# A change to a kernel

A Trainium2 kernel in raw Bass. Each change is traced through the code before it is run; then its result is given, and at the end why.

## The inputs

From the reference program:

~~~python
kernel_name = 'mk_hybrid_d1_jaxref_r8_55ced4'
~~~

The reference program's inputs, by name, type and shape:

~~~text
L0_attn_a_x: float32 [8, 256, 256]
L0_attn_a_nu_log: float32 [32]
L0_attn_a_theta_log: float32 [32]
L0_attn_a_B_re: float32 [32, 256]
L0_attn_a_B_im: float32 [32, 256]
L0_attn_a_C_re: float32 [256, 32]
L0_attn_a_C_im: float32 [256, 32]
L0_attn_a_D: float32 [256]
L0_attn_b_Wq: float32 [256, 256]
L0_attn_b_bq: float32 [256]
L0_attn_b_Wk: float32 [256, 256]
L0_attn_b_bk: float32 [256]
L0_attn_b_Wv: float32 [256, 256]
L0_attn_b_bv: float32 [256]
L0_attn_b_Wo: float32 [256, 256]
L0_attn_b_bo: float32 [256]
L0_ffn_W_up: float32 [1024, 256]
L0_ffn_W_gate: float32 [1024, 256]
L0_ffn_W_down: float32 [256, 1024]
~~~

## The kernel

This version passes the check below. Parts that the changes do not touch are left out, as marked.

~~~python
import concourse.bass as bass
from concourse import mybir
from contextlib import ExitStack
def hybrid_block_kernel(nc, x, nu, theta, b_re, b_im, c_re, c_im, dvec,
                        wq, bq, wk, bk, wv, bv, wo, bo, w_up, w_gate, w_down, out):
    F32, F16, BF16, I32 = mybir.dt.float32, mybir.dt.float16, mybir.dt.bfloat16, mybir.dt.int32
    ALU, ACT, AX = mybir.AluOpType, mybir.ActivationFunctionType, mybir.AxisListType
    P = 128
    B, T, D = x.shape
    TT = T // P
    KD = D // P
    FE = w_up.shape[1]
    NE = FE // P
    H = 16
    HD = D // H
    HT = P // HD
    NST = b_re.shape[1]
    HG = 4
    NG = H // HG
    SLOT = HG * T + HG * P
    CR = 6 * HD
    LN_EPS, Q_EPS = 1e-5, 1e-8
    UP = 2.0 ** 11
    KHID = 0.25 / (UP * UP)
    NEG = -1.0e30
    ROUND = 12582912.0
    ROUND16 = 192.0
    TWO_PI = 6.283185
    Q_PART = (0, 1, 2, 0, 0, 1)
    K_PART = (0, 1, 0, 1, 2, 0)
    NORM_SCALE = (1.0, UP, 1.0, UP)
    ctx = ExitStack()
    with ctx:
        def sb(name, shape, dt):
            return ctx.enter_context(nc.sbuf_tensor(name, shape, dt))
        def sem(name):
            return ctx.enter_context(nc.semaphore(name))
        wu_q = sb("wu_q", [P, KD, FE], F16)
        wg_q = sb("wg_q", [P, KD, FE], F16)
# ... lines 40 to 69 left out
        k_tanh = sb("k_tanh", [P, 1], F32)
# ... lines 71 to 81 left out
        x3 = sb("x3", [P, TT, D], F32)
# ... lines 83 to 91 left out
        hT_lo = {n: sb(f"h{n}T_lo", [P, KD, T], F16) for n in (1, 3)}
        rec = sb("rec", [P, 4, T], F32)
        rec_o = sb("rec_o", [P, T], F32)
        th = sb("th", [P, 3, T], F32)
        up1 = sb("up1", [P, 2, T], F32)
        hid = sb("hid", [P, 2, 2, T], F32)
        hid_hi = sb("hid_hi", [P, NE, T], F16)
        hid_lo = sb("hid_lo", [P, NE, T], F16)
        qk = sb("qk", [P, 2 * KD, T], F32)
        qk_r = sb("qk_r", [P, 2 * KD, T], F32)
        parts = sb("parts", [P, 3, 2 * KD, T], BF16)
        q_st = sb("q_st", [P, H, T], BF16)
        k_st = sb("k_st", [P, H, T], BF16)
# ... lines 105 to 114 left out
        scratch = nc.dram_tensor("qk_parts", (2, 3, P, KD, T), BF16, kind="Internal").ap()
        ffn_ps = [ctx.enter_context(nc.psum_tensor(f"ffn_ps{n}", [P, 2, T], F32)) for n in range(3)]
        att_ps = ctx.enter_context(nc.psum_tensor("att_ps", [P, 3, 512], F32))
        att_side = ctx.enter_context(nc.psum_tensor("att_side", [P, 512], F32))
        ffn_side = ctx.enter_context(nc.psum_tensor("ffn_side", [P, 512], F32))
# ... lines 120 to 153 left out
        s_ug = [sem(f"up_gate{f}_done") for f in range(2)]
        s_th = [sem(f"tanh{f}_done") for f in range(2)]
        s_up1 = [sem(f"gated_up{f}_ready") for f in range(2)]
        s_hid = [sem(f"hidden{f}_ready") for f in range(2)]
        s_hhi = [sem(f"hidden{f}_high_ready") for f in range(2)]
        s_hlo = [sem(f"hidden{f}_low_ready") for f in range(2)]
# ... lines 160 to 164 left out
        s_qkb = sem("biased_q_and_k_ready")
        s_p0, s_r1, s_p1, s_p2 = sem("part0_ready"), sem("rest1_ready"), sem("part1_ready"), sem("part2_ready")
# ... lines 167 to 187 left out
        s_out = sem("out_written")
        def runs(part):
            starts = [c for c in range(len(part)) if c == 0 or part[c] != part[c - 1] + 1]
            return [(c, e - c) for c, e in zip(starts, starts[1:] + [len(part)])]
        N2 = 2 * NG
        ST = 16 * (len(runs(Q_PART)) + len(runs(K_PART)))
# ... lines 194 to 208 left out
        def settled(eng):
            eng.nop(nofuse=True)
        block = ctx.enter_context(nc.Block())
        @block.sync
        def _(sp):
# ... lines 214 to 218 left out
            for dst, src in small[:13]:
                sp.dma_start(dst, src).then_inc(s_w, 16)
            for m, w in enumerate((w_up, w_gate, w_down)):
                sp.dma_start(w_f[m][:, :].rearrange("p (k e) -> p k e", e=w.shape[1]),
                             w.rearrange("(k p) e -> p k e", p=P)).then_inc(s_wf[m], 16)
            for dst, src in small[13:]:
                sp.dma_start(dst, src).then_inc(s_w, 16)
            def load_x(q):
                sp.wait_ge(s_xd, q * TT)
                sp.wait_ge(s_h[0], q)
                sp.dma_start(xin[:, :, :], x_v[q]).then_inc(s_x, 16)
            def write_parts(q):
                sp.wait_ge(s_p2, q + 1)
                for m in range(2):
                    sp.dma_start(scratch[m].rearrange("a p k t -> p a k t"),
                                 parts[:, :, m * KD:(m + 1) * KD, :]).then_inc(s_sw, 16)
            def stacks(q):
                sp.wait_ge(s_sw, q * 32 + 32)
                for m, stack, part in ((0, q_st, Q_PART), (1, k_st, K_PART)):
                    rows = scratch[m].rearrange("a (i g) k t -> (a i) (g k t)", g=HT)
                    for c, n in runs(part):
                        sp.dma_start(stack[c * HD:(c + n) * HD].rearrange("i h t -> i (h t)"),
                                     rows[part[c] * HD:(part[c] + n) * HD]).then_inc(s_st, 16)
            def max_rows(q):
                sp.wait_ge(s_ms, q + 1)
                for a in range(3):
                    sp.dma_start(q_st[CR + a:CR + a + 1], nmax_t[a * H:(a + 1) * H]).then_inc(s_mr, 16)
            def store(q):
                sp.wait_ge(s_res[1], q + 1)
                sp.dma_start(o_v[q], x4[:, :, :]).then_inc(s_out, 16)
            def trip(b, att=True, qkv=True, load=True, ffn=True):
                if load:
                    load_x(b + 3)
                if att:
                    max_rows(b)
                if qkv:
                    write_parts(b + 1)
                if qkv:
                    if att:
                        sp.wait_ge(s_lt, b * N2 + N2)
                        settled(sp)
                    stacks(b + 1)
                if ffn:
                    store(b - 1)
                    sp.wait_ge(s_out, b * 16)
                    settled(sp)
# ... lines 265 to 274 left out
        def _(pool):
            g = nc.gpsimd
            n = [0]
            def link(ins):
                n[0] += 1
                ins.then_inc(s_pprep, 1)
                pool.wait_ge(s_pprep, n[0])
# ... lines 282 to 287 left out
            g.tensor_copy(steps[:, :], steps_i[:, :]).then_inc(s_const, 1)
            def norm_rstd(n_, q):
                pool.wait_ge(s_mv[n_], q + 1)
                settled(pool)
                g.tensor_scalar(vs[:, n_], mv[:, n_, :, 1], LN_EPS, NORM_SCALE[n_] ** -2,
                                ALU.add, ALU.mult).then_inc(s_vs[n_], 1)
                pool.wait_ge(s_vs[n_], q + 1)
                g.tensor_tensor(rstd[:, n_], vs[:, n_], expo[:, 0:1].to_broadcast([P, TT]),
                                ALU.pow).then_inc(s_rstd[n_], 1)
            def skip(q):
                pool.wait_ge(s_h[0], q + 1)
                for t in range(TT):
                    g.tensor_tensor(xd[:, t], h[0][:, t], d_b[:, :], ALU.mult).then_inc(s_dh, 1)
                for t in range(TT):
                    pool.wait_ge(s_dh, q * TT + t + 1)
                    g.tensor_tensor(xd[:, t], xd[:, t], xin[:, t], ALU.add).then_inc(s_xd, 1)
            def hidden_low(f, q, u):
                pool.wait_ge(s_hhi[f], q * (NE // 2) + u + 1)
                g.tensor_tensor(hid_lo[:, 2 * u:2 * u + 2], hid[:, u % 2], hid_hi[:, 2 * u:2 * u + 2],
                                ALU.subtract).then_inc(s_hlo[f], 1)
            def add_bias(q, first):
                pool.wait_ge(s_res[0], q + 1)
                if not first:
                    pool.wait_ge(s_x3, q)
                for t in range(TT):
                    ins = g.tensor_tensor(x2b[:, t], x2[:, t], bo_b[:, :], ALU.add)
                ins.then_inc(s_xbo, 1)
            def mask(q, k):
                v = pexp[:, k % 2]
                for m, blocks in enumerate((v[:, 0:HG * T].rearrange("p (h q) -> p h q", h=HG)[:, :, 0:P],
                                            v[:, HG * T:SLOT].rearrange("p (h q) -> p h q", h=HG))):
                    pool.wait_ge(s_exp, q * N2 + 2 * k + m + 1)
                    settled(pool)
                    g.affine_select(out=blocks, in_=blocks, compare_op=ALU.is_ge, fill=0.0, base=0,
                                    pattern=[[0, HG], [1, P]], channel_multiplier=-1).then_inc(s_msk, 1)
# ... lines 323 to 335 left out
            g.memset(k_st[:, :, :], 1.0).then_inc(s_const, 1)
            norm_rstd(1, 0)
            norm_rstd(0, 1)
            hidden_low(0, 0, 0)
            hidden_low(0, 0, 1)
            def trip(b, att=True, qkv=True, rec=True, load=True, ffn=True):
                if att:
                    add_bias(b, first=not ffn)
                if qkv:
                    hidden_low(0, b + 1, 2)
                    hidden_low(0, b + 1, 3)
                if rec:
                    skip(b + 2)
                if qkv:
                    norm_rstd(2, b + 1)
                if rec:
                    norm_rstd(1, b + 2)
                if ffn:
                    hidden_low(1, b - 1, 0)
                if att:
                    mask(b, 0)
                    mask(b, 1)
                if ffn:
                    hidden_low(1, b - 1, 1)
                if att:
                    mask(b, 2)
                if load:
                    norm_rstd(0, b + 3)
                if att:
                    mask(b, 3)
                if ffn:
                    hidden_low(1, b - 1, 2)
                    hidden_low(1, b - 1, 3)
                if rec:
                    hidden_low(0, b + 2, 0)
                if att:
                    norm_rstd(3, b)
                if rec:
                    hidden_low(0, b + 2, 1)
            trip(-1, att=False, ffn=False)
            trip(0, ffn=False)
            with nc.gpsimd.Fori(1, B - 3) as b:
                trip(b)
            trip(B - 3, load=False)
            trip(B - 2, load=False, rec=False)
            trip(B - 1, load=False, rec=False, qkv=False)
            for u in range(NE // 2):
                hidden_low(1, B - 1, u)
        @block.scalar
        def _(act):
            a = nc.scalar
            def copy_hT(n, q):
                act.wait_ge(s_tr[n], q + 1)
                dst = hT[n] if n in hT else hT_hi[n]
                a.copy(dst[:, :, :], side[n][:, :].rearrange("p (k t) -> p k t", k=KD)).then_inc(s_hi[n], 1)
            def tanh(f, q, e):
                act.wait_ge(s_ug[f], q * NE + e + 1)
                if e >= 3:
                    act.wait_ge(s_up1[f], q * NE + e - 2)
                a.activation(th[:, e % 3], ffn_ps[e % 3][:, 0], ACT.Tanh, scale=k_tanh[:, 0:1]).then_inc(s_th[f], 1)
            def high(f, q, u):
                act.wait_ge(s_hid[f], q * NE + 2 * u + 2)
                a.copy(hid_hi[:, 2 * u:2 * u + 2], hid[:, u % 2]).then_inc(s_hhi[f], 1)
            def swiglu(f, q, es):
                for e in es:
                    tanh(f, q, e)
                    if e % 2 == 1 and e >= 3:
                        high(f, q, e // 2 - 1)
            def biased(q, m):
                act.wait_ge(s_qk, q * 2 + m + 1)
                for t in range(KD):
                    ins = a.activation(qk[:, m * KD + t], att_ps[:, m, t * T:(t + 1) * T], ACT.Identity,
                                       bias=(bq4, bk_c)[m][:, t:t + 1], scale=(HD ** -0.5, 1.0)[m])
                ins.then_inc(s_qkb, 1)
            def part0(q):
                act.wait_ge(s_qkb, q * 2 + 2)
                a.copy(parts[:, 0], qk[:, :, :]).then_inc(s_p0, 1)
            def part1(q):
                act.wait_ge(s_r1, q + 1)
                a.copy(parts[:, 1], qk_r[:, :, :]).then_inc(s_p1, 1)
            def max_turned(q):
                act.wait_ge(s_mt, q + 1)
                a.copy(nmax_t[:, :], att_side[0:3 * H, 0:P].bitcast(BF16)).then_inc(s_ms, 1)
            def exp(q, k):
                if k >= 2:
                    act.wait_ge(s_pv, q * NG + k - 1)
                for m, (c0, c1, src) in enumerate((
                        (0, HG * T, att_ps[:, 0:2, :].rearrange("p a b -> p (a b)")),
                        (HG * T, SLOT, att_ps[:, 2, :]))):
                    act.wait_ge(s_lt, q * N2 + 2 * k + m + 1)
                    a.activation(pexp[:, k % 2, c0:c1], src, ACT.Exp).then_inc(s_exp, 1)
            def copy_heads(q, half):
                act.wait_ge(s_pv, q * NG + 2 * half + 2)
                a.copy(uT[:, half], att_side[:, :]).then_inc(s_uc, 1)
            def copy_oT(q):
                act.wait_ge(s_ot, q + 1)
                a.copy(oT[:, :, :], att_ps[:, 2, :].rearrange("p (k t) -> p k t", k=KD)).then_inc(s_oT, 1)
            act.wait_ge(s_nu, 32)
            a.activation(col[:, 0:1], nu_c[:, :], ACT.Exp)
            a.activation(col[:, 1:2], th_c[:, :], ACT.Exp).then_inc(s_theta, 1)
            act.wait_ge(s_mag, 1)
            a.activation(col[:, 3:4], col[:, 2:3], ACT.Exp).then_inc(s_theta, 1)
            act.wait_ge(s_phase, 1)
            a.activation(sin_t[:, :], turn[:, 0], ACT.Sin, scale=TWO_PI)
            a.activation(cos_t[:, :], turn[:, 1], ACT.Sin, scale=TWO_PI).then_inc(s_sin, 1)
            copy_hT(0, 0)
            for m in range(3):
                act.wait_ge(s_wf[m], 16)
                if m:
                    act.wait_ge(s_abs, m)
                a.activation(absw[:, :], w_f[m][:, :], ACT.Abs, accum_out=wsum[:, m:m + 1]).then_inc(s_abs, 1)
            act.wait_ge(s_w, 16 * len(small))
            a.activation(bq4[:, :], bq_c[:, :], ACT.Copy, scale=HD ** -0.5).then_inc(s_bq, 1)
            act.wait_ge(s_bq, 1)
            copy_hT(1, 0)
            act.wait_ge(s_tab, 1)
            swiglu(0, 0, range(6))
            def trip(b, att=True, qkv=True, rec=True, ffn=True):
                if rec:
                    copy_hT(0, b + 2)
                if qkv:
                    swiglu(0, b + 1, (6, 7))
                    high(0, b + 1, 3)
                if ffn:
                    copy_hT(3, b - 1)
                    swiglu(1, b - 1, (0, 1))
                if qkv:
                    copy_hT(2, b + 1)
                if ffn:
                    swiglu(1, b - 1, (2,))
                if att:
                    max_turned(b)
                if qkv:
                    biased(b + 1, 0)
                    biased(b + 1, 1)
                if ffn:
                    swiglu(1, b - 1, (3,))
                if qkv:
                    part0(b + 1)
                if att:
                    exp(b, 0)
                if ffn:
                    swiglu(1, b - 1, (4,))
                if att:
                    exp(b, 1)
                if rec:
                    copy_hT(1, b + 2)
                if qkv:
                    part1(b + 1)
                if ffn:
                    swiglu(1, b - 1, (5,))
                if att:
                    exp(b, 2)
                    copy_heads(b, 0)
                if ffn:
                    swiglu(1, b - 1, (6,))
                if att:
                    exp(b, 3)
                if ffn:
                    swiglu(1, b - 1, (7,))
                if att:
                    copy_heads(b, 1)
                if ffn:
                    high(1, b - 1, 3)
                if rec:
                    swiglu(0, b + 2, (0,))
                if att:
                    copy_oT(b)
                if rec:
                    swiglu(0, b + 2, (1, 2))
                    if ffn:
                        act.wait_ge(s_dn[1], b)
                    swiglu(0, b + 2, (3, 4, 5))
            trip(-1, att=False, ffn=False)
            trip(0, ffn=False)
            with nc.scalar.Fori(1, B - 2) as b:
                trip(b)
            trip(B - 2, rec=False)
            trip(B - 1, rec=False, qkv=False)
            copy_hT(3, B - 1)
            swiglu(1, B - 1, range(NE))
            high(1, B - 1, NE // 2 - 1)
        @block.vector
        def _(dve):
            v = nc.vector
            n = [0]
            def link(ins):
                n[0] += 1
                ins.then_inc(s_prep, 1)
                dve.wait_ge(s_prep, n[0])
            def moments(m, q, src):
                for t in range(TT):
                    ins = v.bn_stats(stats[:, m, t], src[:, t])
                ins.then_inc(s_st0[m], 1)
                dve.wait_ge(s_st0[m], q + 1)
                settled(dve)
                for t in range(TT):
                    ins = v.bn_aggr(mv[:, m, t], stats[:, m, t])
                ins.then_inc(s_mv[m], 1)
            def normalise(m, q, src):
                dve.wait_ge(s_rstd[m], q + 1)
                for t in range(TT):
                    ins = v.tensor_scalar(h[m][:, t], src[:, t], mv[:, m, t, 0:1], rstd[:, m, t:t + 1],
                                          ALU.subtract, ALU.mult)
                ins.then_inc(s_h[m], 1)
            def low(m, q):
                dve.wait_ge(s_hi[m], q + 1)
                v.tensor_tensor(hT_lo[m][:, :, :], side[m][:, :].rearrange("p (k t) -> p k t", k=KD),
                                hT_hi[m][:, :, :], ALU.subtract).then_inc(s_lo[m], 1)
            def recurrence(q):
                dve.wait_ge(s_bu, q + 1)
                v.tensor_tensor(rec[:, 0], att_side[:, 0:T], rot_in[:, 0], ALU.mult)
                v.tensor_tensor(rec[:, 1], att_side[:, T:2 * T], rot_in[:, 1], ALU.mult).then_inc(s_rot, 1)
                dve.wait_ge(s_rot, q * 2 + 1)
                v.tensor_tensor(rec[:, 2], rec[:, 0], rec[:, 1], ALU.add).then_inc(s_rot, 1)
                dve.wait_ge(s_rot, q * 2 + 2)
                v.tensor_tensor_scan(rec[:, 3], decay[:, :], rec[:, 2], 0.0, ALU.mult, ALU.add).then_inc(s_rec, 1)
                dve.wait_ge(s_rec, q * 2 + 1)
                v.tensor_tensor(rec_o[:, :], rec[:, 3], rot_out[:, :], ALU.mult).then_inc(s_rec, 1)
            def residual1(q):
                dve.wait_ge(s_xd, q * TT + TT)
                dve.wait_ge(s_y, q + 1)
                v.tensor_tensor(x1[:, :, :].rearrange("p t d -> p (t d)"), att_side[:, :],
                                xd[:, :, :].rearrange("p t d -> p (t d)"), ALU.add).then_inc(s_x1, 1)
                dve.wait_ge(s_x1, q + 1)
            def hidden(f, q, es):
                for e in es:
                    dve.wait_ge(s_th[f], q * NE + e + 1)
                    if e >= 4 and e % 2 == 0:
                        dve.wait_ge(s_hlo[f], q * (NE // 2) + e // 2 - 1)
                    v.scalar_tensor_tensor(up1[:, e % 2], th[:, e % 3], 1.0, ffn_ps[e % 3][:, 0],
                                           ALU.add, ALU.mult).then_inc(s_up1[f], 1)
                    dve.wait_ge(s_up1[f], q * NE + e + 1)
                    v.scalar_tensor_tensor(hid[:, (e // 2) % 2, e % 2], up1[:, e % 2], KHID, ffn_ps[e % 3][:, 1],
                                           ALU.mult, ALU.mult).then_inc(s_hid[f], 1)
            def ffn_residual(f, q, src, dst):
                dve.wait_ge(s_dn[f], q + 1)
                v.scalar_tensor_tensor(dst[:, :, :].rearrange("p t d -> p (t d)"), ffn_side[:, :], k_down[:, 1:2],
                                       src[:, :, :].rearrange("p t d -> p (t d)"),
                                       ALU.mult, ALU.add).then_inc(s_res[f], 1)
            def take_v(q):
                dve.wait_ge(s_v, q + 1)
                for t in range(TT):
                    ins = v.tensor_tensor(v_s[:, t, :, 0:HD],
                                          att_ps[:, 2, t * D:(t + 1) * D].rearrange("p (h d) -> p h d", h=H),
                                          bv_b[:, :].rearrange("p (h d) -> p h d", h=H), ALU.add)
                ins.then_inc(s_vr, 1)
            def rest1(q):
                dve.wait_ge(s_p0, q + 1)
                v.tensor_tensor(qk_r[:, :, :], qk[:, :, :], parts[:, 0], ALU.subtract).then_inc(s_r1, 1)
            def part2(q):
                dve.wait_ge(s_p1, q + 1)
                v.tensor_tensor(parts[:, 2], qk_r[:, :, :], parts[:, 1], ALU.subtract).then_inc(s_p2, 1)
            def row_max(q, g):
                hs = slice(g * HG, (g + 1) * HG)
                dve.wait_ge(s_s, q * N2 + 2 * g + 1)
                v.tensor_reduce(nmax[:, 1, hs], att_ps[:, 0:2, :].rearrange("p a (h k) -> p (a h) k", k=T), AX.X,
                                ALU.max, negate=True).then_inc(s_max, 1)
                dve.wait_ge(s_s, q * N2 + 2 * g + 2)
                v.tensor_reduce(nmax[:, 0, hs], att_ps[:, 2, :].rearrange("p (h k) -> p h k", k=P), AX.X,
                                ALU.max, negate=True).then_inc(s_max, 1)
# ... lines 597 to 605 left out
            def normalise_heads(q, half):
# ... lines 607 to 614 left out
                ins.then_inc(s_on, 1)
            def residual3(q):
                dve.wait_ge(s_wo, q + 1)
                dve.wait_ge(s_xbo, q + 1)
                v.tensor_tensor(x3[:, :, :].rearrange("p t d -> p (t d)"), att_side[:, :],
                                x2b[:, :, :].rearrange("p t d -> p (t d)"), ALU.add).then_inc(s_x3, 1)
                dve.wait_ge(s_x3, q + 1)
            for s in range(2):
                v.memset(sgn[2 * NST * s:2 * NST * s + NST, :], 1.0)
                v.memset(sgn[2 * NST * s + NST:2 * NST * (s + 1), :], -1.0)
            dve.wait_ge(s_theta, 1)
            v.tensor_scalar(col[:, 2:3], col[:, 0:1], -1.0, -1.0, ALU.mult, ALU.add).then_inc(s_mag, 1)
            link(v.tensor_scalar(col[:, 6:7], col[:, 1:2], 0.15915494309189535, None, ALU.mult))
            link(v.tensor_scalar(col[:, 7:8], col[:, 6:7], ROUND, ROUND, ALU.add, ALU.subtract))
# ... lines 629 to 644 left out
            link(v.tensor_scalar(col[:, 11:12], col[:, 3:4], col[:, 3:4], -1.0, ALU.mult, ALU.mult))
            v.tensor_scalar(col[:, 4:5], col[:, 11:12], 1.0, 0.0, ALU.add, ALU.max).then_inc(s_omg, 1)
            v.tensor_scalar(decay[:, :], steps[:, :], 0.0, col[:, 3:4], ALU.mult, ALU.add)
            normalise(0, 0, xin)
# ... lines 649 to 669 left out
            quantise(0, wu_q)
            quantise(1, wg_q)
            v.tensor_scalar(k_tanh[:, :], wscale[:, 0:1], 0.5 / UP, None, ALU.mult).then_inc(s_tab, 1)
            link(v.tensor_scalar(k_down[:, 0:1], wscale[:, 0:1], wscale[:, 1:2], 2.0, ALU.mult, ALU.mult))
            normalise(1, 0, x1)
            low(1, 0)
            hidden(0, 0, range(2))
            quantise(2, wd_q)
            link(v.tensor_scalar(k_down[:, 1:2], k_down[:, 0:1], wscale[:, 2:3], None, ALU.mult))
            dve.wait_ge(s_x, 32)
            moments(0, 1, xin)
            hidden(0, 0, (2, 3))
            normalise(0, 1, xin)
            hidden(0, 0, (4, 5))
            def trip(b, att=True, qkv=True, rec=True, load=True, ffn=True):
                if att:
                    row_max(b, 0)
                if qkv:
                    hidden(0, b + 1, (6, 7))
                if att:
                    row_max(b, 1)
                if rec:
                    recurrence(b + 2)
                if att:
                    row_max(b, 2)
# ... lines 695 to 701 left out
                if qkv:
                    moments(2, b + 1, x2)
                if ffn:
                    low(3, b - 1)
# ... lines 706 to 711 left out
                if ffn:
                    hidden(1, b - 1, (0, 1))
                if rec:
                    moments(1, b + 2, x1)
                if ffn:
                    hidden(1, b - 1, (2,))
                if rec:
                    normalise(1, b + 2, x1)
                if ffn:
                    hidden(1, b - 1, (3,))
                if qkv:
                    rest1(b + 1)
                if ffn:
                    hidden(1, b - 1, (4,))
                if rec:
                    low(1, b + 2)
                if ffn:
                    hidden(1, b - 1, (5,))
                if qkv:
                    part2(b + 1)
                if load:
                    dve.wait_ge(s_x, b * 16 + 64)
                    moments(0, b + 3, xin)
                if ffn:
                    hidden(1, b - 1, (6,))
                if load:
                    normalise(0, b + 3, xin)
                if ffn:
                    hidden(1, b - 1, (7,))
                if qkv:
                    if att:
                        dve.wait_ge(s_pv, b * NG + NG)
# ... lines 744 to 747 left out
                if rec:
                    if ffn:
                        dve.wait_ge(s_hlo[1], b * (NE // 2) - 1)
                    hidden(0, b + 2, (0, 1))
                    if ffn:
                        dve.wait_ge(s_hlo[1], b * (NE // 2))
                    hidden(0, b + 2, (2,))
                if ffn:
                    ffn_residual(1, b - 1, x3, x4)
                    dve.wait_ge(s_res[1], b)
                if rec:
                    hidden(0, b + 2, (3,))
                if att:
                    residual3(b)
                    moments(3, b, x3)
                if rec:
                    hidden(0, b + 2, (4,))
                if att:
                    normalise(3, b, x3)
                if rec:
                    hidden(0, b + 2, (5,))
            trip(-1, att=False, ffn=False)
            trip(0, ffn=False)
            with nc.vector.Fori(1, B - 3) as b:
                trip(b)
            trip(B - 3, load=False)
            trip(B - 2, load=False, rec=False)
            trip(B - 1, load=False, rec=False, qkv=False)
            low(3, B - 1)
            hidden(1, B - 1, range(NE))
            dve.wait_ge(s_out, (B - 1) * 16)
            ffn_residual(1, B - 1, x3, x4)
        @block.tensor
        def _(pe):
            t_ = nc.tensor
            def transpose_norm(m, q):
                pe.wait_ge(s_h[m], q + 1)
                for t in range(TT):
                    for c in range(KD):
                        ins = t_.transpose(side[m][:, c * T + t * P:c * T + (t + 1) * P],
                                           h[m][:, t, c * P:(c + 1) * P], ident[:, :])
                ins.then_inc(s_tr[m], 1)
            def input_maps(q):
                pe.wait_ge(s_hi[0], q + 1)
                for m in range(2):
                    for c in range(KD):
                        ins = t_.matmul(att_side[:, m * T:(m + 1) * T], bu_w[:, c, m], hT[0][:, c],
                                        start=(c == 0), stop=(c == KD - 1))
                ins.then_inc(s_bu, 1)
            def output_map(q):
                pe.wait_ge(s_rec, q * 2 + 2)
                for t in range(TT):
                    ins = t_.matmul(att_side[:, t * D:(t + 1) * D], rec_o[:, t * P:(t + 1) * P], c_w[:, :],
                                    start=True, stop=True)
                ins.then_inc(s_y, 1)
            def up_gate(f, q, es):
                m = 2 * f + 1
                if es[0] == 0:
                    pe.wait_ge(s_hi[m], q + 1)
                    pe.wait_ge(s_lo[m], q + 1)
                for e in es:
                    if e >= 3:
                        pe.wait_ge(s_hid[f], q * NE + e - 2)
                    for j, w in enumerate((wu_q, wg_q)):
                        for c in range(KD):
                            for part, src in enumerate((hT_hi[m], hT_lo[m])):
                                ins = t_.matmul(ffn_ps[e % 3][:, j], w[:, c, e * P:(e + 1) * P], src[:, c],
                                                start=(c == 0 and part == 0), stop=(c == KD - 1 and part == 1))
                    ins.then_inc(s_ug[f], 1)
            def down(f, q, t):
                for e in range(NE):
                    if t == 0 and e in (0, NE - 2):
                        pe.wait_ge(s_hlo[f], q * (NE // 2) + NE // 2 - (e == 0))
                    for part, src in enumerate((hid_hi, hid_lo)):
                        ins = t_.matmul(ffn_side[:, t * D:(t + 1) * D], src[:, e, t * P:(t + 1) * P], wd_q[:, e],
                                        start=(e == 0 and part == 0), stop=(e == NE - 1 and part == 1))
                if t == TT - 1:
                    ins.then_inc(s_dn[f], 1)
            def project(q, m):
                pe.wait_ge(s_hi[2], q + 1)
                for t in range(KD):
                    for c in range(KD):
                        ins = t_.matmul(att_ps[:, m, t * T:(t + 1) * T], (wq_s, wk_s)[m][:, c, t * P:(t + 1) * P],
                                        hT[2][:, c], start=(c == 0), stop=(c == KD - 1))
                ins.then_inc(s_qk, 1)
            def project_v(q):
                for t in range(TT):
                    for c in range(KD):
                        ins = t_.matmul(att_ps[:, 2, t * D:(t + 1) * D], hT[2][:, c, t * P:(t + 1) * P],
                                        wv_s[:, c], start=(c == 0), stop=(c == KD - 1))
                ins.then_inc(s_v, 1)
            def scores(q, g):
                if g == 0:
                    pe.wait_ge(s_st, q * ST + ST)
                    pe.wait_ge(s_vr, q + 1)
                else:
                    pe.wait_ge(s_max, q * N2 + 2 * g - 1)
                m2 = causal[:, :].unsqueeze(1).to_broadcast([P, 2, P])
                for j in range(HG // 2):
                    t_.matmul(att_ps[:, j, :].rearrange("p (h k) -> p h k", h=2)[:, :, P:T], ident_b[:, :], m2,
                              start=True, stop=False, skip_group_check=True)
                    for hh in range(2):
                        hd = g * HG + 2 * j + hh
                        ins = t_.matmul(att_ps[:, j, hh * T:(hh + 1) * T], q_st[0:CR, hd, P:T], k_st[0:CR, hd],
                                        start=False, stop=(hh == 1), skip_group_check=True)
                ins.then_inc(s_s, 1)
                if g:
                    pe.wait_ge(s_max, q * N2 + 2 * g)
                m4 = causal[:, :].unsqueeze(1).to_broadcast([P, HG, P])
                t_.matmul(att_ps[:, 2, :].rearrange("p (h k) -> p h k", h=HG), ident_b[:, :], m4,
                          start=True, stop=False, skip_group_check=True)
                for hh in range(HG):
                    hd = g * HG + hh
                    ins = t_.matmul(att_ps[:, 2, hh * P:(hh + 1) * P], q_st[0:CR, hd, 0:P], k_st[0:CR, hd, 0:P],
                                    start=False, stop=(hh == HG - 1), skip_group_check=True)
                ins.then_inc(s_s, 1)
            def turn_max(q):
                pe.wait_ge(s_mp, q * 4 + 4)
                settled(pe)
                for t in range(TT):
                    ins = t_.transpose(att_side[0:3 * H, t * P // 2:(t + 1) * P // 2].bitcast(BF16),
                                       nmax_p[:, t].rearrange("p a h -> p (a h)"), ident_b[:, :])
                ins.then_inc(s_mt, 1)
# ... lines 871 to 902 left out
            def turn_heads(q, half):
                pe.wait_ge(s_uc, q * 2 + half + 1)
                pe.wait_ge(s_exp, q * N2 + N2)
                for t in range(TT):
                    for g in range(2):
                        c0 = t * 2 * P + g * P
                        ins = t_.transpose(att_ps[:, half, c0:c0 + P],
                                           uT[:, half, g * T + t * P:g * T + (t + 1) * P], ident[:, :])
                ins.then_inc(s_ut, 1)
            def turn_back(q):
                pe.wait_ge(s_on, q * 2 + 2)
                for t in range(TT):
                    for c in range(KD):
                        ins = t_.transpose(att_ps[:, 2, c * T + t * P:c * T + (t + 1) * P],
                                           o[:, t, c * P:(c + 1) * P], ident[:, :])
                ins.then_inc(s_ot, 1)
            def project_out(q):
                pe.wait_ge(s_oT, q + 1)
                for t in range(TT):
                    for c in range(KD):
                        ins = t_.matmul(att_side[:, t * D:(t + 1) * D], oT[:, c, t * P:(t + 1) * P], wo_s[:, c],
                                        start=(c == 0), stop=(c == KD - 1))
                ins.then_inc(s_wo, 1)
# ... lines 926 to 930 left out
            for m in range(3):
                pe.wait_ge(s_abs, m + 1)
                t_.matmul(ffn_ps[m][:, 0, 0:1], ones[:, :], wsum[:, m:m + 1], start=True, stop=True).then_inc(s_tot, 1)
            output_map(0)
            transpose_norm(1, 0)
            pe.wait_ge(s_quant, 2)
            up_gate(0, 0, range(2))
            pe.wait_ge(s_quant, 3)
            up_gate(0, 0, range(2, 6))
            pe.wait_ge(s_const, 3)
            def trip(b, att=True, qkv=True, rec=True, ffn=True):
                if att:
# ... lines 943 to 946 left out
                if att:
                    scores(b, 0)
                if qkv:
                    up_gate(0, b + 1, (6, 7))
                if att:
                    scores(b, 1)
                if rec:
                    input_maps(b + 2)
                if qkv:
                    down(0, b + 1, 0)
# ... lines 957 to 987 left out
                if att:
                    if qkv:
                        pe.wait_ge(s_qkb, b * 2 + 4)
                    logits_t(b, 0)
                if ffn:
# ... lines 993 to 1020 left out
                    turn_heads(b, 1)
                if rec:
                    if ffn:
                        pe.wait_ge(s_hid[1], b * NE - 1)
                    up_gate(0, b + 2, (0,))
                if att:
                    if qkv:
                        pe.wait_ge(s_vr, b + 2)
                    turn_back(b)
                if rec:
                    if ffn:
                        pe.wait_ge(s_hid[1], b * NE)
                    up_gate(0, b + 2, (1,))
                if ffn:
                    if rec:
# ... lines 1036 to 1038 left out
                if rec:
                    up_gate(0, b + 2, (2,))
                if ffn:
                    down(1, b - 1, 1)
                if rec:
                    up_gate(0, b + 2, (3,))
                if att:
                    project_out(b)
                if rec:
                    up_gate(0, b + 2, (4, 5))
            trip(-1, att=False, ffn=False)
            trip(0, ffn=False)
            with nc.tensor.Fori(1, B - 2) as b:
# ... lines 1052 to 1055 left out
            transpose_norm(3, B - 1)
            up_gate(1, B - 1, range(NE))
            down(1, B - 1, 0)
            down(1, B - 1, 1)
def kernel(**inputs):
# ... lines 1061 to 1067 left out
    laid = {
        "x": a["a_x"],
        "nu": np.tile(a["a_nu_log"], 4).reshape(128, 1), "theta": np.tile(a["a_theta_log"], 4).reshape(128, 1),
# ... lines 1071 to 1078 left out
    for name, v in laid.items():
        v = np.ascontiguousarray(v)
        arrays[f"in_{name}"] = v
        args.append(nc.dram_tensor(f"in_{name}", v.shape, mybir.dt.from_np(v.dtype), kind="ExternalInput").ap())
    args.append(nc.dram_tensor("out_0", a["a_x"].shape, mybir.dt.float32, kind="ExternalOutput").ap())
# ... lines 1084 to 1087 left out
~~~

## The check

Each version is built for the chip and then run in the instruction-level simulator with its race detector on. The run must end, and the outputs must be finite and agree with the reference within bounds. A version can fail by a data race, a semaphore race, a deadlock, NaN or inf, wrong values, a read of memory that it has not written, or a refusal by the build. The simulator fills memory that was never written with NaN and refuses most reads of bytes that still belong to an earlier tile.

## Change 1, to the kernel above

~~~diff
--- before.py
+++ after.py
@@ -92,8 +92,8 @@
         hT_lo = {n: sb(f"h{n}T_lo", [P, KD, T], F16) for n in (1, 3)}
         rec = sb("rec", [P, 4, T], F32)
         rec_o = sb("rec_o", [P, T], F32)
-        th = sb("th", [P, 3, T], F32)
-        up1 = sb("up1", [P, 2, T], F32)
+        th = sb("th", [P, 2, 2, T], F32)
+        up1 = sb("up1", [P, 2, 2, T], F32)
         hid = sb("hid", [P, 2, 2, T], F32)
         hid_hi = sb("hid_hi", [P, NE, T], F16)
         hid_lo = sb("hid_lo", [P, NE, T], F16)
@@ -337,10 +337,13 @@
             norm_rstd(1, 0)
             norm_rstd(0, 1)
             hidden_low(0, 0, 0)
-            hidden_low(0, 0, 1)
             def trip(b, att=True, qkv=True, rec=True, load=True, ffn=True):
                 if att:
                     add_bias(b, first=not ffn)
+                if qkv:
+                    hidden_low(0, b + 1, 1)
+                if ffn:
+                    norm_rstd(3, b - 1)
                 if qkv:
                     hidden_low(0, b + 1, 2)
                     hidden_low(0, b + 1, 3)
@@ -354,10 +357,10 @@
                     hidden_low(1, b - 1, 0)
                 if att:
                     mask(b, 0)
+                if ffn:
+                    hidden_low(1, b - 1, 1)
+                if att:
                     mask(b, 1)
-                if ffn:
-                    hidden_low(1, b - 1, 1)
-                if att:
                     mask(b, 2)
                 if load:
                     norm_rstd(0, b + 3)
@@ -368,10 +371,6 @@
                     hidden_low(1, b - 1, 3)
                 if rec:
                     hidden_low(0, b + 2, 0)
-                if att:
-                    norm_rstd(3, b)
-                if rec:
-                    hidden_low(0, b + 2, 1)
             trip(-1, att=False, ffn=False)
             trip(0, ffn=False)
             with nc.gpsimd.Fori(1, B - 3) as b:
@@ -379,6 +378,7 @@
             trip(B - 3, load=False)
             trip(B - 2, load=False, rec=False)
             trip(B - 1, load=False, rec=False, qkv=False)
+            norm_rstd(3, B - 1)
             for u in range(NE // 2):
                 hidden_low(1, B - 1, u)
         @block.scalar
@@ -388,31 +388,25 @@
                 act.wait_ge(s_tr[n], q + 1)
                 dst = hT[n] if n in hT else hT_hi[n]
                 a.copy(dst[:, :, :], side[n][:, :].rearrange("p (k t) -> p k t", k=KD)).then_inc(s_hi[n], 1)
-            def tanh(f, q, e):
-                act.wait_ge(s_ug[f], q * NE + e + 1)
-                if e >= 3:
-                    act.wait_ge(s_up1[f], q * NE + e - 2)
-                a.activation(th[:, e % 3], ffn_ps[e % 3][:, 0], ACT.Tanh, scale=k_tanh[:, 0:1]).then_inc(s_th[f], 1)
+            def tanh(f, q, u):
+                act.wait_ge(s_ug[f], q * NE + 2 * u + 1)
+                if u >= 2:
+                    act.wait_ge(s_up1[f], q * (NE // 2) + u - 1)
+                a.activation(th[:, u % 2], ffn_ps[2 * u % 3][:, :], ACT.Tanh, scale=k_tanh[:, 0:1]).then_inc(s_th[f], 1)
             def high(f, q, u):
-                act.wait_ge(s_hid[f], q * NE + 2 * u + 2)
+                act.wait_ge(s_hid[f], q * (NE // 2) + u + 1)
                 a.copy(hid_hi[:, 2 * u:2 * u + 2], hid[:, u % 2]).then_inc(s_hhi[f], 1)
-            def swiglu(f, q, es):
-                for e in es:
-                    tanh(f, q, e)
-                    if e % 2 == 1 and e >= 3:
-                        high(f, q, e // 2 - 1)
+            def swiglu(f, q, us):
+                for u in us:
+                    tanh(f, q, u)
+                    if u:
+                        high(f, q, u - 1)
             def biased(q, m):
                 act.wait_ge(s_qk, q * 2 + m + 1)
                 for t in range(KD):
                     ins = a.activation(qk[:, m * KD + t], att_ps[:, m, t * T:(t + 1) * T], ACT.Identity,
                                        bias=(bq4, bk_c)[m][:, t:t + 1], scale=(HD ** -0.5, 1.0)[m])
                 ins.then_inc(s_qkb, 1)
-            def part0(q):
-                act.wait_ge(s_qkb, q * 2 + 2)
-                a.copy(parts[:, 0], qk[:, :, :]).then_inc(s_p0, 1)
-            def part1(q):
-                act.wait_ge(s_r1, q + 1)
-                a.copy(parts[:, 1], qk_r[:, :, :]).then_inc(s_p1, 1)
             def max_turned(q):
                 act.wait_ge(s_mt, q + 1)
                 a.copy(nmax_t[:, :], att_side[0:3 * H, 0:P].bitcast(BF16)).then_inc(s_ms, 1)
@@ -449,51 +443,40 @@
             act.wait_ge(s_bq, 1)
             copy_hT(1, 0)
             act.wait_ge(s_tab, 1)
-            swiglu(0, 0, range(6))
+            swiglu(0, 0, range(2))
             def trip(b, att=True, qkv=True, rec=True, ffn=True):
                 if rec:
                     copy_hT(0, b + 2)
                 if qkv:
-                    swiglu(0, b + 1, (6, 7))
+                    swiglu(0, b + 1, (2, 3))
                     high(0, b + 1, 3)
                 if ffn:
                     copy_hT(3, b - 1)
-                    swiglu(1, b - 1, (0, 1))
+                    swiglu(1, b - 1, (0,))
                 if qkv:
                     copy_hT(2, b + 1)
                 if ffn:
-                    swiglu(1, b - 1, (2,))
+                    swiglu(1, b - 1, (1,))
                 if att:
                     max_turned(b)
                 if qkv:
                     biased(b + 1, 0)
                     biased(b + 1, 1)
-                if ffn:
-                    swiglu(1, b - 1, (3,))
-                if qkv:
-                    part0(b + 1)
                 if att:
                     exp(b, 0)
                 if ffn:
-                    swiglu(1, b - 1, (4,))
+                    swiglu(1, b - 1, (2,))
                 if att:
                     exp(b, 1)
                 if rec:
                     copy_hT(1, b + 2)
-                if qkv:
-                    part1(b + 1)
-                if ffn:
-                    swiglu(1, b - 1, (5,))
                 if att:
                     exp(b, 2)
                     copy_heads(b, 0)
                 if ffn:
-                    swiglu(1, b - 1, (6,))
+                    swiglu(1, b - 1, (3,))
                 if att:
                     exp(b, 3)
-                if ffn:
-                    swiglu(1, b - 1, (7,))
-                if att:
                     copy_heads(b, 1)
                 if ffn:
                     high(1, b - 1, 3)
@@ -502,10 +485,10 @@
                 if att:
                     copy_oT(b)
                 if rec:
-                    swiglu(0, b + 2, (1, 2))
+                    tanh(0, b + 2, 1)
                     if ffn:
                         act.wait_ge(s_dn[1], b)
-                    swiglu(0, b + 2, (3, 4, 5))
+                    high(0, b + 2, 0)
             trip(-1, att=False, ffn=False)
             trip(0, ffn=False)
             with nc.scalar.Fori(1, B - 2) as b:
@@ -513,7 +496,7 @@
             trip(B - 2, rec=False)
             trip(B - 1, rec=False, qkv=False)
             copy_hT(3, B - 1)
-            swiglu(1, B - 1, range(NE))
+            swiglu(1, B - 1, range(NE // 2))
             high(1, B - 1, NE // 2 - 1)
         @block.vector
         def _(dve):
@@ -558,16 +541,20 @@
                 v.tensor_tensor(x1[:, :, :].rearrange("p t d -> p (t d)"), att_side[:, :],
                                 xd[:, :, :].rearrange("p t d -> p (t d)"), ALU.add).then_inc(s_x1, 1)
                 dve.wait_ge(s_x1, q + 1)
-            def hidden(f, q, es):
-                for e in es:
-                    dve.wait_ge(s_th[f], q * NE + e + 1)
-                    if e >= 4 and e % 2 == 0:
-                        dve.wait_ge(s_hlo[f], q * (NE // 2) + e // 2 - 1)
-                    v.scalar_tensor_tensor(up1[:, e % 2], th[:, e % 3], 1.0, ffn_ps[e % 3][:, 0],
-                                           ALU.add, ALU.mult).then_inc(s_up1[f], 1)
-                    dve.wait_ge(s_up1[f], q * NE + e + 1)
-                    v.scalar_tensor_tensor(hid[:, (e // 2) % 2, e % 2], up1[:, e % 2], KHID, ffn_ps[e % 3][:, 1],
-                                           ALU.mult, ALU.mult).then_inc(s_hid[f], 1)
+            def hidden(f, q, ks):
+                for k in ks:
+                    u = k // 2
+                    if k % 2 == 0:
+                        dve.wait_ge(s_th[f], q * (NE // 2) + u + 1)
+                        if u >= 2:
+                            dve.wait_ge(s_hlo[f], q * (NE // 2) + u - 1)
+                        v.scalar_tensor_tensor(up1[:, u % 2], th[:, u % 2], 1.0, ffn_ps[k % 3][:, :],
+                                               ALU.add, ALU.mult).then_inc(s_up1[f], 1)
+                    else:
+                        dve.wait_ge(s_ug[f], q * NE + k + 1)
+                        dve.wait_ge(s_up1[f], q * (NE // 2) + u + 1)
+                        v.scalar_tensor_tensor(hid[:, u % 2], up1[:, u % 2], KHID, ffn_ps[k % 3][:, :],
+                                               ALU.mult, ALU.mult).then_inc(s_hid[f], 1)
             def ffn_residual(f, q, src, dst):
                 dve.wait_ge(s_dn[f], q + 1)
                 v.scalar_tensor_tensor(dst[:, :, :].rearrange("p t d -> p (t d)"), ffn_side[:, :], k_down[:, 1:2],
@@ -580,6 +567,12 @@
                                           att_ps[:, 2, t * D:(t + 1) * D].rearrange("p (h d) -> p h d", h=H),
                                           bv_b[:, :].rearrange("p (h d) -> p h d", h=H), ALU.add)
                 ins.then_inc(s_vr, 1)
+            def part0(q):
+                dve.wait_ge(s_qkb, q * 2 + 2)
+                v.tensor_copy(parts[:, 0], qk[:, :, :]).then_inc(s_p0, 1)
+            def part1(q):
+                dve.wait_ge(s_r1, q + 1)
+                v.tensor_copy(parts[:, 1], qk_r[:, :, :]).then_inc(s_p1, 1)
             def rest1(q):
                 dve.wait_ge(s_p0, q + 1)
                 v.tensor_tensor(qk_r[:, :, :], qk[:, :, :], parts[:, 0], ALU.subtract).then_inc(s_r1, 1)
@@ -680,14 +673,21 @@
             moments(0, 1, xin)
             hidden(0, 0, (2, 3))
             normalise(0, 1, xin)
-            hidden(0, 0, (4, 5))
             def trip(b, att=True, qkv=True, rec=True, load=True, ffn=True):
                 if att:
                     row_max(b, 0)
                 if qkv:
+                    hidden(0, b + 1, (4,))
+                if ffn:
+                    moments(3, b - 1, x3)
+                if qkv:
+                    hidden(0, b + 1, (5,))
+                if att:
+                    row_max(b, 1)
+                if qkv:
                     hidden(0, b + 1, (6, 7))
-                if att:
-                    row_max(b, 1)
+                if ffn:
+                    normalise(3, b - 1, x3)
                 if rec:
                     recurrence(b + 2)
                 if att:
@@ -720,24 +720,28 @@
                 if ffn:
                     hidden(1, b - 1, (3,))
                 if qkv:
+                    part0(b + 1)
+                if ffn:
+                    hidden(1, b - 1, (4,))
+                if qkv:
                     rest1(b + 1)
-                if ffn:
-                    hidden(1, b - 1, (4,))
                 if rec:
                     low(1, b + 2)
                 if ffn:
                     hidden(1, b - 1, (5,))
                 if qkv:
-                    part2(b + 1)
+                    part1(b + 1)
                 if load:
                     dve.wait_ge(s_x, b * 16 + 64)
                     moments(0, b + 3, xin)
                 if ffn:
                     hidden(1, b - 1, (6,))
+                if qkv:
+                    part2(b + 1)
+                if ffn:
+                    hidden(1, b - 1, (7,))
                 if load:
                     normalise(0, b + 3, xin)
-                if ffn:
-                    hidden(1, b - 1, (7,))
                 if qkv:
                     if att:
                         dve.wait_ge(s_pv, b * NG + NG)
@@ -755,17 +759,10 @@
                 if ffn:
                     ffn_residual(1, b - 1, x3, x4)
                     dve.wait_ge(s_res[1], b)
+                if att:
+                    residual3(b)
                 if rec:
                     hidden(0, b + 2, (3,))
-                if att:
-                    residual3(b)
-                    moments(3, b, x3)
-                if rec:
-                    hidden(0, b + 2, (4,))
-                if att:
-                    normalise(3, b, x3)
-                if rec:
-                    hidden(0, b + 2, (5,))
             trip(-1, att=False, ffn=False)
             trip(0, ffn=False)
             with nc.vector.Fori(1, B - 3) as b:
@@ -773,6 +770,8 @@
             trip(B - 3, load=False)
             trip(B - 2, load=False, rec=False)
             trip(B - 1, load=False, rec=False, qkv=False)
+            moments(3, B - 1, x3)
+            normalise(3, B - 1, x3)
             low(3, B - 1)
             hidden(1, B - 1, range(NE))
             dve.wait_ge(s_out, (B - 1) * 16)
@@ -800,19 +799,23 @@
                     ins = t_.matmul(att_side[:, t * D:(t + 1) * D], rec_o[:, t * P:(t + 1) * P], c_w[:, :],
                                     start=True, stop=True)
                 ins.then_inc(s_y, 1)
-            def up_gate(f, q, es):
+            def up_gate(f, q, ks):
                 m = 2 * f + 1
-                if es[0] == 0:
+                if ks[0] == 0:
                     pe.wait_ge(s_hi[m], q + 1)
                     pe.wait_ge(s_lo[m], q + 1)
-                for e in es:
-                    if e >= 3:
-                        pe.wait_ge(s_hid[f], q * NE + e - 2)
-                    for j, w in enumerate((wu_q, wg_q)):
+                for k in ks:
+                    u, j = k // 2, k % 2
+                    if k >= 3 and j:
+                        pe.wait_ge(s_up1[f], q * (NE // 2) + u)
+                    elif k >= 3:
+                        pe.wait_ge(s_hid[f], q * (NE // 2) + u - 1)
+                    for e in (2 * u, 2 * u + 1):
                         for c in range(KD):
                             for part, src in enumerate((hT_hi[m], hT_lo[m])):
-                                ins = t_.matmul(ffn_ps[e % 3][:, j], w[:, c, e * P:(e + 1) * P], src[:, c],
-                                                start=(c == 0 and part == 0), stop=(c == KD - 1 and part == 1))
+                                ins = t_.matmul(ffn_ps[k % 3][:, e % 2], (wu_q, wg_q)[j][:, c, e * P:(e + 1) * P],
+                                                src[:, c], start=(c == 0 and part == 0),
+                                                stop=(c == KD - 1 and part == 1))
                     ins.then_inc(s_ug[f], 1)
             def down(f, q, t):
                 for e in range(NE):
@@ -934,9 +937,9 @@
             output_map(0)
             transpose_norm(1, 0)
             pe.wait_ge(s_quant, 2)
-            up_gate(0, 0, range(2))
+            up_gate(0, 0, (0, 1))
             pe.wait_ge(s_quant, 3)
-            up_gate(0, 0, range(2, 6))
+            up_gate(0, 0, (2, 3))
             pe.wait_ge(s_const, 3)
             def trip(b, att=True, qkv=True, rec=True, ffn=True):
                 if att:
@@ -947,9 +950,11 @@
                 if att:
                     scores(b, 0)
                 if qkv:
+                    up_gate(0, b + 1, (4, 5))
+                if att:
+                    scores(b, 1)
+                if qkv:
                     up_gate(0, b + 1, (6, 7))
-                if att:
-                    scores(b, 1)
                 if rec:
                     input_maps(b + 2)
                 if qkv:
@@ -1021,7 +1026,7 @@
                     turn_heads(b, 1)
                 if rec:
                     if ffn:
-                        pe.wait_ge(s_hid[1], b * NE - 1)
+                        pe.wait_ge(s_up1[1], b * (NE // 2))
                     up_gate(0, b + 2, (0,))
                 if att:
                     if qkv:
@@ -1029,7 +1034,7 @@
                     turn_back(b)
                 if rec:
                     if ffn:
-                        pe.wait_ge(s_hid[1], b * NE)
+                        pe.wait_ge(s_hid[1], b * (NE // 2))
                     up_gate(0, b + 2, (1,))
                 if ffn:
                     if rec:
@@ -1040,12 +1045,10 @@
                     up_gate(0, b + 2, (2,))
                 if ffn:
                     down(1, b - 1, 1)
+                if att:
+                    project_out(b)
                 if rec:
                     up_gate(0, b + 2, (3,))
-                if att:
-                    project_out(b)
-                if rec:
-                    up_gate(0, b + 2, (4, 5))
             trip(-1, att=False, ffn=False)
             trip(0, ffn=False)
             with nc.tensor.Fori(1, B - 2) as b:
~~~

### Trace

1. The hunks, in order.
- `th` goes from 3 slots to `[P, 2, 2, T]` and `up1` to `[P, 2, 2, T]`.
- GpSimd: `hidden_low(0, ·, 1)` and `norm_rstd(3, ·)` move to the next trip's head; `hidden_low(1, b - 1, 1)` moves before `mask(b, 1)`; `norm_rstd(3, B - 1)` is added.
- ScalarE: `tanh`, `high` and `swiglu` count pairs `u`; `part0` and `part1` leave; the trip is reordered.
- VectorE: `hidden` counts steps `k` and newly waits on `s_ug`; `part0` and `part1` arrive; norm 3 moves to the next trip and the epilogue.
- TensorE: step `k` fills `ffn_ps[k % 3]` with up (even `k`) or gate (odd `k`) columns for `e = 2u, 2u + 1`; two cross-phase waits are recounted; steps 4 and 5 move.

2. Sizes. `high(0, b + 1, 3)` as last pair gives `NE = 8`. Two `att_ps` rows of 512 hold `HG * T`, so `T = 256`, and each `ffn_ps[n]` is 2 KiB, one bank. Per sequence `s_ug` still counts 8, while `s_th`, `s_up1`, `s_hid`, `s_hhi` and `s_hlo` count 4. Steps 0..7 use banks 0,1,2,0,1,2,0,1.

3. Can TensorE overwrite a bank still being read (`q = 0`)?
- `k = 3` reuses bank 0 of `k = 0`, read by tanh 0 and then `up1` 0; it waits `s_up1 >= 1`.
- `k = 4` reuses bank 1 of `k = 1`, read by `hid` 0; it waits `s_hid >= 1`.
- `k = 5` waits `s_up1 >= 2`, `k = 6` waits `s_hid >= 2`, `k = 7` waits `s_up1 >= 3`; each names the reader of `k - 3`.

Readers are ordered too: tanh `u` waits `s_ug >= 2u + 1`, `up1` waits `s_th >= u + 1`, and `hid` waits `s_ug >= k + 1`. No two engines meet in one bank.

4. Accumulation. A bank holds two groups, `e % 2 = 0` and then 1. The first ends before the second's `start`. The Trainium skill, "PSUM — Partial Sum Buffer", says a starting matmul clears bits and leaves data, so the first result survives. Element `[:, e % 2]` of `hid[:, u % 2]` lands in `hid_hi[:, 2u + e % 2]`, which matches column block `e` in `down`.

5. Phase change from `(1, b - 1)` to `(0, b + 2)`, at `b = 1`. Bank 0 was last used by `k = 6`; `s_up1[1] >= 4` is `up1` 3. Bank 1 was last used by `k = 7`; `s_hid[1] >= 4` is `hid` 3. Bank 2 (`k = 5`, count 3) is rewritten after that same wait. The `s_up1[1]` wait also frees both `th` slots, through `s_ug`. In trip -1, `down(0, 0, 0)` has waited `s_hlo[0] >= 4` before the next fill.

6. SBUF slots within a phase.
- `th[:, 0]` at `u = 2` waits `s_up1 >= 1`.
- `up1[:, 0]` at `u = 2` follows tanh 2, then `k = 4`, then `s_hid >= 1`, which is its last reader.
- `hid[:, 0]` at `k = 5` follows `s_hlo >= 1` taken at `k = 4`, which covers `high` 0 through `s_hhi`.
- Across phases the unchanged `s_hlo[1]` waits of 3 and 4 (`b = 1`) precede the writes at `k = 1` and `k = 3`.

7. Is `hid_hi` rewritten under `down`? `high(0, b + 2, 0)` stands after `act.wait_ge(s_dn[1], b)`. `high(1, b - 1, 0)` now comes earlier, but after `copy_hT(2, b + 1)`, which descends from `x2` and so from `down(0, b + 1, ·)`. The call that writes `x2` is among the left-out lines.

8. `part0` and `part1` on VectorE. The chain is `s_qkb`, `s_p0`, `s_r1`, `s_p1`, `s_p2`, and each same-engine read has its wait, as the Trainium skill, "VectorE: DVE Perf Modes", requires. Is `parts[:, 0]` still being read by `write_parts(b)`? `stacks(b)` waits `s_sw`, `scores(b, 0)` waits `s_st`, and `biased(b + 1, ·)` follows a later TensorE `project`. That chain also guards `qk` and `qk_r`. An SBUF float32 to bfloat16 copy is legal there, and the subtractions take up the rounding.

9. Norm 3 moved. `residual3(b - 1)` ends with `dve.wait_ge(s_x3, q + 1)`, so `moments(3, b - 1, x3)` reads finished data. `residual3(b)` rewrites `x3` after `dve.wait_ge(s_res[1], b)`, which descends from `normalise(3, b - 1)`. Trips 1..B-1 cover `q = 0..B-2` and the epilogue covers `B - 1`, on both VectorE and GpSimd.

10. Progress at the trip head, `q = b + 1`. The previous trip left `s_up1[0]` and `s_hid[0]` at `4q + 2` and `s_hlo[0]` at `4q + 1`.
- TensorE steps 4, 5 and 6 have their waits already met; step 7 needs `hidden` 4.
- `hidden` 4 needs tanh 2, which follows `copy_hT(0, b + 2)` and step 4.
- `hidden` 6 needs `s_hlo >= 4q + 2`; GpSimd reaches it after `add_bias(b)`, whose counts come from earlier trips, and after `high` 1.
- `norm_rstd(3, b - 1)` needs `moments`, which precedes `hidden` 5.

The prologue leaves the same counts: tanh 0, tanh 1, `high` 0, steps 0..3, and bank 2 only after `s_quant >= 3`. No cycle forms here.

11. Progress mid-trip.
- `high` 1 before `exp(b, 1)` needs `hidden` 3, whose VectorE predecessors need only `norm_rstd(1, b + 2)`, ahead of the masks.
- `hidden_low(1, ·, 1)` sits after `mask(b, 0)` and needs `high` 1, issued after `exp(b, 0)`.
- `high` 2 before `exp(b, 3)` needs `hidden` 5, behind `low(1, b + 2)`, whose copy is earlier on ScalarE.
- One dependence is new: `max_turned(b)` now stands behind `high` 0, hence behind `hidden(1, b - 1, (0, 1))`. A cycle needs a VectorE instruction up to that point to depend on `s_ms` or on what ScalarE raises after it, such as `s_qkb` or `s_exp`; no printed line does.

12. Trip tail. TensorE runs steps 0, 1, 2, `down(1, b - 1, 1)`, `project_out`, step 3; VectorE runs `hidden` 0..2, `ffn_residual`, `residual3`, `hidden` 3; ScalarE runs tanh 0, `copy_oT`, tanh 1, `high` 0. The three orders agree.

13. Left out: VectorE lines 706 to 711, TensorE lines 943 to 946, 957 to 987 and 1036 to 1038, with the place of `transpose_norm(3, b - 1)`. SBUF grows by 3 KiB per partition, and the total cannot be formed.

14. Weighing. No printed line shows a fault. The riskiest new access is the refill of `ffn_ps[0]` and `ffn_ps[1]` at the phase change, closed by `pe.wait_ge(s_up1[1], b * (NE // 2))` and `pe.wait_ge(s_hid[1], b * (NE // 2))`. What remains is a possible deadlock through unprinted lines (steps 11 and 13), then space. The forecast is a pass.

Verdict before the run: it passes the check (chance of passing: 74 in 100).

### Result

The version passed the check.

## Why change 1 passed

A near version deadlocked:

~~~text
DeadlockException: Deadlock detected!
simulate(): machine quiescent with 23 timeline(s) still parked — deadlock:
  core 0 I-1062: parked on SemWait { wait: SyncWait { sync_type: semaphore, id: 143, ant_name: Some("norm3_transposed"), wait_mode: sem_ge_imm, wait_value: Some(8), wait_reg: None }, receive_overhead_ns: 8 }
  core 0 I-2023: parked on SemWait { wait: SyncWait { sync_type: semaphore, id: 147, ant_name: Some("norm3T_copied"), wait_mode: sem_ge_imm, wait_value: Some(8), wait_reg: None }, receive_overhead_ns: 7 }
[cut]
~~~

From that version to this one:

~~~diff
--- before.py
+++ after.py
@@ -379,4 +379,5 @@
             trip(B - 2, load=False, rec=False)
             trip(B - 1, load=False, rec=False, qkv=False)
+            norm_rstd(3, B - 1)
             for u in range(NE // 2):
                 hidden_low(1, B - 1, u)
@@ -770,4 +771,6 @@
             trip(B - 2, load=False, rec=False)
             trip(B - 1, load=False, rec=False, qkv=False)
+            moments(3, B - 1, x3)
+            normalise(3, B - 1, x3)
             low(3, B - 1)
             hidden(1, B - 1, range(NE))
~~~

The change defers norm 3 by one trip. Under `if ffn:`, trip `b` now runs `moments(3, b - 1, x3)`, `norm_rstd(3, b - 1)` and `normalise(3, b - 1, x3)`. Trips 1 to `B - 1` cover sequences 0 to `B - 2`, so `s_h[3]` stops at `B - 1`. In the earlier kernel, trip `b` ran `normalise(3, b, x3)` itself, so the last trip supplied the last count.

The deciding rule comes from the code: every wait needs increments that reach its value. TensorE's epilogue runs `transpose_norm(3, B - 1)`, which waits `pe.wait_ge(s_h[m], q + 1)`, that is `B`. Three added epilogue lines supply it: `moments(3, B - 1, x3)` raises `s_mv[3]`, GpSimd's `norm_rstd(3, B - 1)` raises `s_rstd[3]`, and `normalise(3, B - 1, x3)` raises `s_h[3]`.

The near version lacks all three. I-1062 waits for `norm3_transposed` at 8, likely `copy_hT(3, B - 1)` on `s_tr[3]`, which makes `B` 8. I-2023 waits for `norm3T_copied` at 8, likely `low(3, B - 1)` on `s_hi[3]`. TensorE's own wait is not among the printed lines of the message. No run with only one of the two hunks is shown, and the simulator's pass settles nothing about the chip.

The trace in hindsight. Step 9 decided it: trips cover `q = 0..B-2`, the epilogues `B - 1`. Step 14 ranked the `ffn_ps` refill as riskiest; the near run failed at norm 3 instead.

Step 11 is false in "need only `norm_rstd(1, b + 2)`": those predecessors also wait, for instance `low(3, b - 1)` on `s_hi[3]`, `normalise(3, b - 1, x3)` on `s_rstd[3]`, and `hidden` 2 on `s_th[1]`. Step 11 also undercounts in "One dependence is new": `exp(b, 1)` now stands behind `high(1, b - 1, 1)`, and `mask(b, 1)` behind `hidden_low(1, b - 1, 1)`, and neither order held in the earlier kernel. The pass shows no cycle there.

The counts in steps 2 to 6, 10 and 13 recount correctly. Steps 7, 8, 10 and 11 leaned on left-out calls. The pass settles, for the simulator, the doubts over deadlock through unprinted lines and SBUF space.

To carry over. When a stage moves from index `b` to `b - 1` of a pipelined trip, check that every engine taking part in it gains an epilogue call for `B - 1`, and count each of its semaphores up to the value that the last waiter asks for.
